# A change to a kernel

A Trainium2 kernel in raw Bass. Each change is traced through the code before it is run; then its result is given, and at the end why.

## The kernel

This version passes the check below. Parts that the changes do not touch are left out, as marked.

~~~python
from contextlib import ExitStack
import concourse.bass as bass
from concourse import mybir
F32 = mybir.dt.float32
ALU = mybir.AluOpType
ACT = mybir.ActivationFunctionType
AX = mybir.AxisListType
P = 128
class Turn:
    def __init__(self, bank, full, free, turn):
        self.bank, self.full, self.free = bank, full, free
        self.before, self.after = turn, turn + 1
class Banks:
    def __init__(self, banks, fulls, frees):
        self.places = list(zip(banks, fulls, frees))
        self.taken, self.at = 0, {}
    def take(self, name):
        turn, b = divmod(self.taken, len(self.places))
        self.taken += 1
        self.at[name] = Turn(*self.places[b], turn)
        return self.at[name]
class Passed:
    def __init__(self, eng):
        self.eng, self.values = eng, {}
    def wait_ge(self, sem, value):
        if self.values.get(id(sem), 0) < value:
            self.eng.wait_ge(sem, value)
            self.values[id(sem)] = value
class Steps:
    def __init__(self, gen, steps, first, final):
        self.gen, self.steps, self.first, self.final, self.done = gen, steps, first, final, 0
    def at(self, moment):
        if not self.first <= moment <= self.final:
            return
        upto = (moment - self.first + 1) * self.steps // (self.final - self.first + 1)
        while self.done < upto:
            next(self.gen, None)
            self.done += 1
        if moment == self.final:
            for _ in self.gen:
                pass
class Halves:
    def __init__(self, gen, count, first, final):
        self.gen, self.count, self.first, self.final, self.done = gen, count, first, final, 0
    def at(self, moment):
        while self.done < self.count and self.done * (self.final - self.first) < self.count * (moment - self.first):
            next(self.gen)
            self.done += 1
    def rest(self):
        while self.done < self.count:
            next(self.gen)
            self.done += 1
def build(nc, d, out):
    NB, T, H = d["L0_attn_x"].shape
    INNER = d["L0_attn_W_dt"].shape[0]
    NS = d["L0_attn_A_log"].shape[1]
    E, I, _ = d["L0_ffn_gate_proj"].shape
    NMOD = 6
    TT, HK, DK = T // P, H // P, INNER // P
    BC = 2 * NS
    NGRP, GRP = 4, E // 4
    EPS = 1e-5
    NEG, TAKEN = -3.0e38, 1.0e38
    NEAR = 2e-38
    NU = 2 * NS
    NG = NB * NU
    RING, AHEAD = 5, 2
    SUMS, LATER = 4, NS // 2 - 2
    B_RING, C_RING, W_RING = 4, 3, 2
    B_LEAD, C_LEAD = 3, 2
    HB = 2
    FAR = 1e30
    SLOWEST = 1e-25
    MOE_RING = 2
    EXPERTS_AT = (38, 131)
    EP = E // 2
    LAST_EXPERTS_AT = (37, 136)
    HALVES = 4 * (E + 1)
    EARLY = 4
    ACT_LAG, DVE_LAG, POOL_LAG, SP_LAG = 1, 2, 3, 2
    TAIL = 14
    HT = T // 2
    W2 = 2 * H
    ROUTE_V = 18
    assert I == P and DK == 4 and TT * H == 2 * T
    ctx = ExitStack()
    with ctx:
        def sb(name, shape, dt=F32):
            return ctx.enter_context(nc.sbuf_tensor(name, shape, dt))
        def sem(name):
            return ctx.enter_context(nc.semaphore(name))
# ... lines 92 to 110 left out
        xt = sb("xt", [P, 2, TT, H])
# ... lines 112 to 114 left out
        ga_row = sb("ga_row", [P, H])
        gb_row = sb("gb_row", [P, H])
        mod_col = sb("mod_col", [P, 2 * HK])
        xb = sb("xb", [P, DK + 2, T])
# ... lines 119 to 132 left out
        w_all = sb("w_all", [P, W_RING, 2, HT])
        sums = sb("sums", [P, TT])
        squares = sb("squares", [P, TT])
        nmean = sb("nmean", [P, TT])
# ... lines 137 to 158 left out
        wmod = ring[:, 0:2 * NMOD * H].rearrange("p (k n) -> p k n", k=2)
        stage = [xt[:, q, :, :].rearrange("p t h -> p (t h)") for q in range(2)] + [
            act[:, :, :, :].rearrange("p r j t -> p (r j t)")]
        c_t = dtx[:, 0, 0:2 * NB].rearrange("p (k b) -> p k b", k=2)
# ... lines 163 to 167 left out
        mbank = ctx.enter_context(nc.psum_tensor("mbank", [P, T], F32))
        hbank = [ctx.enter_context(nc.psum_tensor(f"hbank{k}", [P, 2, T], F32)) for k in range(HB)]
        wbank = [ctx.enter_context(nc.psum_tensor(f"wbank{k}", [P, T], F32)) for k in range(3)]
        mod_dram = nc.dram_tensor("mod_scratch", (NB, NMOD * H), F32, kind="Internal").ap()
        bc_dram = nc.dram_tensor("bc_scratch", (NB, BC, T), F32, kind="Internal").ap()
        w_dram = nc.dram_tensor("w_scratch", (NB, E, T), F32, kind="Internal").ap()
        weights_in, mod_w_in, stage_in = sem("weights_in"), sem("mod_w_in"), [sem(f"stage{k}_in") for k in range(3)]
        x_in, res_in, mods_in = sem("x_in"), sem("res_in"), sem("mods_in")
        ga_in, gb_in, cols_in = sem("ga_in"), sem("gb_in"), sem("cols_in")
        mod_out, row_out = sem("mod_out"), sem("row_out")
        consts = sem("consts")
        scaled_w, a_exp, c_act, c_dve, mod_act, mod_dve = (
            sem(n) for n in ("scaled_w", "a_exp", "c_act", "c_dve", "mod_act", "mod_dve"))
        norm_a, norm_p, normed, conv_act, conv_v, silu_act = (
            sem(n) for n in ("norm_a", "norm_p", "normed", "conv_act", "conv_v", "silu_act"))
        soft_act, dtx_made, dt_cut = sem("soft_act"), sem("dtx_made"), sem("dt_cut")
        gate_act, bc_made, bc_out, w_made, w_stored = (
            sem(n) for n in ("gate_act", "bc_made", "bc_out", "w_made", "w_stored"))
        b_in, c_in = [sem(f"b{k}_in") for k in range(B_RING)], [sem(f"c{k}_in") for k in range(C_RING)]
        w_loaded = [sem(f"w{k}_loaded") for k in range(W_RING)]
        proj_v, route_v, route_act = sem("proj_v"), sem("route_v"), sem("route_act")
        rnorm_a, rnorm_p, rnormed = sem("rnorm_a"), sem("rnorm_p"), sem("rnormed")
        driven, decayed, scanned, c_scaled, added = (
            sem(n) for n in ("driven", "decayed", "scanned", "c_scaled", "added"))
        summed = [sem(f"summed{k}") for k in range(2)]
        etanhed, weighted, down_done, moe_v, moe_out = (
            sem(n) for n in ("etanhed", "weighted", "down_done", "moe_v", "moe_out"))
        work = Banks(wbank, [sem(f"work{k}_full") for k in range(3)], [sem(f"work{k}_free") for k in range(3)])
        chunks = []
        for q in range(0, E, 4):
            chunks.append((d["L0_ffn_gate_proj"][q:q + 4].rearrange("e i h -> i e h"), gate_t[:, q:q + 4, :, :], False))
            chunks.append((d["L0_ffn_up_proj"][q:q + 4].rearrange("e i h -> i e h"), up_t[:, q:q + 4, :, :], False))
            chunks.append((d["L0_ffn_down_proj"][q:q + 4].rearrange("e (k h) i -> h e k i", h=P),
                           down_t[:, q:q + 4, :], True))
        stage_loads = [4 if split else 1 for _, _, split in chunks]
        def staged(n):
            return 16 * sum(stage_loads[k] for k in range(n % 3, n + 1, 3))
        def x1_ready(need, row):
            for h in range(2):
                t = work.at["proj", row, h]
                need.wait_ge(t.free, t.after)
        def xb_ready(need, row):
            t = work.at["conv", row, DK - 1]
            need.wait_ge(t.free, t.after)
        def unit_freed(need, g):
            p, u = divmod(g, NS)
            if u < 4:
                need.wait_ge(added, 2 * p + u // 2 + 1)
            else:
                need.wait_ge(summed[u % 2], 16 * (LATER * p + (u - 4) // 2 + 1))
        def xb_at(row, q):
            return q if q < 2 else 2 + (q - 2) + 2 * (row % 2)
        def streams(slot, stage):
            behind, coming = slot - 1, slot + 1
            plan = [] if slot else [("chunks", 0, 2 * (len(chunks) - EARLY), 4, 40)]
            if behind >= 0:
                plan += [("mix1", behind, 4, 6, 9), ("load_res", behind, 1, 12, 12), ("load_gb", behind, 1, 55, 58),
                         ("project", behind, 4, 13, 18), ("stats", behind, 5, 20, 26),
                         ("turn", behind, 4, 28, 28), ("pick", behind, 5, 30, 32), ("weigh", behind, 2, 36, 37)]
            plan += [("step_sizes1", slot, 9, 1, 7), ("load_ga", slot, 1, 44, 54), ("gates", slot, 9, 34, 42),
                     ("mix0", slot, 4, 54, 62)]
            if coming < NB:
                plan += [("load_x", coming, 1, 25, 31), ("norms", coming, 12, 31, 45), ("turn_in", coming, 2, 54, 55),
                         ("silu_first", coming, 6, 57, 60), ("silu_last", coming, 6, 61, 65),
                         ("rows_bc", coming, 3, 81, 83),
                         ("step_sizes0", coming, 9, 73, 81)]
            return [Steps(stage[name](row), n, first, final) for name, row, n, first, final in plan if name in stage]
        def first_row(stage, begun=None):
            for name in ("load_x", "norms", "turn_in", "silu_first", "silu_last", "rows_bc", "step_sizes0"):
                if name in stage:
                    for _ in begun if begun and name == "norms" else stage[name](0):
                        pass
        def last_streams(stage):
            last = NB - 1
            plan = [("load_res", last, 1, 7, 13), ("mix1", last, 4, 5, 5), ("project", last, 4, 6, 6),
                    ("stats", last, 5, 6, 8), ("turn", last, 4, 12, 13), ("load_gb", last, 1, 14, 26),
                    ("pick", last, 5, 11, 11), ("weigh", last, 2, 24, 25)]
            return [Steps(stage[name](row), n, first, final) for name, row, n, first, final in plan if name in stage]
        def experts_of(row, gen):
            return Halves(gen(row), HALVES, *EXPERTS_AT) if 0 <= row < NB else None
        def experts_at(older, young, moment):
            if older:
                older.at(moment + 3 * NU)
            if young:
                young.at(moment)
        SMALL_LOADS = [(c_t[:, k, :], d["L0_c"][:, k * P:(k + 1) * P].rearrange("b p -> p b")) for k in range(2)]
        SMALL_LOADS += [(wmod, d["L0_wmod"].rearrange("(k p) n -> p k n", p=P))]
        N_MOD_LOADS = len(SMALL_LOADS)
        SMALL_LOADS += [(w_in[:, :, :], d["L0_attn_W_in"].rearrange("(k p) n -> p k n", p=P)),
                        (w_dt[:, :, :], d["L0_attn_W_dt"].rearrange("(k p) n -> p k n", p=P))]
        SMALL_LOADS += [(w_bc[:, :, 0:NS], d["L0_attn_W_B"].rearrange("(k p) n -> p k n", p=P)),
# ... lines 259 to 264 left out
        SMALL_LOADS += [(dst[:, :], d["L0_attn_" + src].rearrange("(k p) -> p k", p=P))
                        for dst, src in ((conv_b, "conv_b"), (b_dt, "b_dt"), (d_par, "D_param"),
                                         (n_scale, "norm_scale"), (n_bias, "norm_bias"))]
        SMALL_LOADS += [(choice_bias[:, :], d["L0_ffn_e_bias"].rearrange("(a e) -> a e", a=1).to_broadcast([P, E]))]
        N_LOADS = len(SMALL_LOADS) - N_MOD_LOADS
        ctx.enter_context(nc.allow_non_contiguous_dma(reason="small vectors onto partitions"))
        block = ctx.enter_context(nc.Block())
        @block.tensor
        def _(eng):
            need = Passed(eng)
            def fill(name):
                t = work.take(name)
                if t.before:
                    need.wait_ge(t.free, t.before)
                return t
            def transposes(name, src, width, full):
                t = work.at[name]
                for q in range(TT):
                    m = eng.transpose(t.bank[0:width, q * P:(q + 1) * P], src(q), ident[:, :])
                m.then_inc(full, 1)
            def turn_in(row):
                for k in range(HK):
                    t = fill(("xn", row, k))
                    need.wait_ge(normed, 2 * row + 2)
                    transposes(("xn", row, k), lambda q: z2[:, q, k * P:(k + 1) * P], P, t.full)
                    yield
            def silu_inputs(row, pair):
                xn = work.at["xn", row, HK - 1]
                for q in (2 * pair, 2 * pair + 1):
                    t = fill(("conv", row, q))
                    need.wait_ge(xn.free, xn.after)
                    for k in range(HK):
                        m = eng.matmul(t.bank[:, :], w_in[:, k, q * P:(q + 1) * P], xn_t[:, k, :],
                                       start=k == 0, stop=k == HK - 1)
                    m.then_inc(t.full, 1)
                    yield
                    yield
                    yield
            def step_sizes(row, pair):
                for m_ in (2 * pair, 2 * pair + 1):
                    t = fill(("dt", row, m_))
                    xb_ready(need, row)
                    for k in range(DK):
                        m = eng.matmul(t.bank[:, :], w_dt[:, k, m_ * P:(m_ + 1) * P], xb[:, xb_at(row, k), :],
                                       start=k == 0, stop=k == DK - 1)
                    m.then_inc(t.full, 1)
                    yield
                    yield
                    yield
            def rows_bc(row):
                t = fill(("bc", row))
                xb_ready(need, row)
                for k in range(DK):
                    m = eng.matmul(t.bank[0:BC, :], w_bc[:, k, :], xb[:, xb_at(row, k), :], start=k == 0,
                                   stop=k == DK - 1)
                m.then_inc(t.full, 1)
                yield
                yield
                yield
            def gates(row):
                xn = work.at["xn", row, HK - 1]
                for q in range(DK):
                    t = fill(("gate", row, q))
                    need.wait_ge(xn.free, xn.after)
                    for k in range(HK):
                        m = eng.matmul(t.bank[:, :], w_in[:, k, (DK + q) * P:(DK + q + 1) * P], xn_t[:, k, :],
                                       start=k == 0, stop=k == HK - 1)
                    m.then_inc(t.full, 1)
                    yield
                    yield
            def project(row):
                for h in range(2):
                    t = fill(("proj", row, h))
# ... lines 338 to 348 left out
                    yield
            def turn(row):
                for k in range(HK):
                    t = fill(("h2", row, k))
# ... lines 353 to 365 left out
            def weigh(row):
                t = fill(("w", row))
                need.wait_ge(route_v, ROUTE_V * (row + 1))
                transposes(("w", row), lambda q: w_tok[:, q, :], E, t.full)
                yield
                yield
            def turn_chunks():
                for n in range(len(chunks)):
                    for half in range(2):
                        t = fill(("turned", n, half))
                        need.wait_ge(stage_in[n % 3], staged(n))
                        for c in range(4):
                            m = eng.transpose(t.bank[:, c * P:(c + 1) * P],
                                              stage[n % 3][:, (4 * half + c) * P:(4 * half + c + 1) * P], ident[:, :])
                        m.then_inc(t.full, 1)
                        yield
            def experts(row):
# ... lines 383 to 386 left out
                for s in range(E + 1):
# ... lines 388 to 399 left out
                    for j in range(2):
                        if s:
                            h, first = divmod(s - 1, EP)
                            e = 2 * first + j
                            need.wait_ge(weighted, n)
                            if e == 0 and 2 * row + h:
                                need.wait_ge(moe_out, 2 * row + h)
                            for u in range(TT // 2):
                                m = eng.matmul(mbank[:, u * H:(u + 1) * H],
                                               act[:, (n - 1) % MOE_RING, j, u * P:(u + 1) * P], down_t[:, e, :],
                                               start=(e == 0 and u == 0), stop=(e == E - 1), skip_group_check=True)
                            if j:
                                m.then_inc(down_done, 1)
                        yield
            def mix(row, pair):
# ... lines 415 to 463 left out
        def _(eng):
            need = Passed(eng)
            def silu_inputs(row, pair):
                for q in (2 * pair, 2 * pair + 1):
# ... lines 468 to 470 left out
                    eng.scalar_tensor_tensor(out=cv[:, 1:T], in0=t.bank[:, 0:T - 1], scalar=conv_w[:, q, 0:1],
                                             in1=cv[:, 1:T], op0=ALU.mult, op1=ALU.add).then_inc(conv_v, 1)
                    need.wait_ge(conv_v, 2 * n - 1)
                    eng.scalar_tensor_tensor(out=cv[:, 0:T - 1], in0=t.bank[:, 1:T], scalar=conv_w[:, q, 2:3],
                                             in1=cv[:, 0:T - 1], op0=ALU.mult, op1=ALU.add).then_inc(conv_v, 1)
                    yield
                    yield
# ... lines 478 to 484 left out
            def step_sizes(row, q):
                for m_ in (2 * q, 2 * q + 1):
                    t = work.at["dt", row, m_]
                    yield
                    need.wait_ge(soft_act, 4 * (DK * row + m_ + 1))
                    eng.tensor_tensor(dt[:, m_, :], dt[:, m_, :], t.bank[:, :], ALU.add).then_inc(t.free, 1)
                    yield
                    yield
            def gates(row):
                for q in range(DK):
                    t = work.at["gate", row, q]
                    need.wait_ge(gate_act, DK * row + q + 1)
                    eng.scalar_tensor_tensor(out=gz[:, q, :], in0=gz[:, q, :], scalar=1.0, in1=t.bank[:, :],
                                             op0=ALU.add, op1=ALU.mult).then_inc(t.free, 1)
                    yield
                    yield
            def project(row):
                for h in range(2):
                    t, n = work.at["proj", row, h], 2 * row + h + 1
# ... lines 504 to 511 left out
                    eng.tensor_tensor(xt[:, row % 2, tiles, :], rows, xt[:, row % 2, tiles, :],
                                      ALU.add).then_inc(t.free, 1)
                    yield
                    yield
            def pick(row):
# ... lines 517 to 521 left out
                eng.scalar_tensor_tensor(out=r_ch[:, :, :], in0=tanhs, scalar=0.5, in1=bias, op0=ALU.mult,
                                         op1=ALU.add).then_inc(route_v, 1)
                eng.tensor_scalar(r_s[:, :, :], tanhs, 1.0, None, ALU.add).then_inc(route_v, 1)
                need.wait_ge(route_v, at + 2)
                eng.scalar_tensor_tensor(out=tanhs, in0=tanhs, scalar=0.5, in1=bias, op0=ALU.mult,
                                         op1=ALU.add).then_inc(route_v, 1)
                members = r_ch[:, :, :].rearrange("p t (g m) -> p (t g) m", m=GRP)
                banked = t.bank[:, 0:TT * E].rearrange("p (g m) -> p g m", m=GRP)
                g_bank, cnt = t.bank[:, 160:176], t.bank[:, 176:192]
                before = t.bank[:, 192:256].rearrange("p (t j i) -> p t j i", t=TT, j=NGRP)
                need.wait_ge(route_v, at + 3)
                eng.tensor_tensor(r_two[:, :, 0:3], banked[:, :, 0:3], members[:, :, 1:4], ALU.add).then_inc(route_v, 1)
                eng.tensor_tensor(r_two[:, :, 3:5], banked[:, :, 0:2], members[:, :, 2:4], ALU.add).then_inc(route_v, 1)
                eng.tensor_tensor(r_two[:, :, 5:6], banked[:, :, 0:1], members[:, :, 3:4], ALU.add).then_inc(route_v, 1)
                need.wait_ge(route_v, at + 6)
                eng.tensor_reduce(r_g[:, :], r_two[:, :, :], AX.X, ALU.max).then_inc(route_v, 1)
# ... lines 538 to 540 left out
                g = r_g[:, :].rearrange("p (t g) -> p t g", g=NGRP)
                this = g.rearrange("p t (g a) -> p t g a", a=1).to_broadcast([P, TT, NGRP, NGRP])
                other = g_bank.rearrange("p (t g) -> p t g", g=NGRP).rearrange("p t (a g) -> p t a g", a=1).to_broadcast([P, TT, NGRP, NGRP])
                low = lower[:, :, :].rearrange("p (a j) i -> p a j i", a=1).to_broadcast([P, TT, NGRP, NGRP])
                need.wait_ge(route_v, at + 5)
                eng.tensor_tensor(before, other, this, ALU.subtract).then_inc(route_v, 1)
# ... lines 547 to 549 left out
                eng.tensor_reduce(cnt, before.rearrange("p t j i -> p (t j) i"), AX.X,
                                  ALU.add).then_inc(route_v, 1)
                need.wait_ge(route_v, at + 8)
                eng.scalar_tensor_tensor(
                    out=r_tmp[:, :, 0:E].rearrange("p t (g m) -> p t g m", m=GRP),
                    in0=cnt.rearrange("p (t g a) -> p t g a", t=TT, a=1).to_broadcast([P, TT, NGRP, GRP]),
                    scalar=1.5, in1=members.rearrange("p (t g) m -> p t g m", t=TT), op0=ALU.is_lt,
                    op1=ALU.mult).then_inc(t.free, 1)
# ... lines 558 to 572 left out
                need.wait_ge(route_v, at + 13)
                eng.tensor_reduce(r_den[:, :], r_w[:, :, :], AX.X, ALU.add).then_inc(route_v, 1)
                need.wait_ge(route_v, at + 14)
                eng.reciprocal(r_rec[:, :], r_den[:, :]).then_inc(route_v, 1)
                need.wait_ge(route_v, at + 15)
                eng.tensor_tensor(w_tok[:, :, :], r_w[:, :, 0:E], r_rec[:, :].rearrange(
                    "p (t a) -> p t a", a=1).to_broadcast([P, TT, E]), ALU.mult).then_inc(route_v, 1)
                assert at + 16 == ROUTE_V * (row + 1)
                yield
            def experts(row):
                for s in range(E + 1):
                    n = E * row + s
                    a = act[:, n % MOE_RING, :, :].rearrange("p j t -> p (j t)")
                    if s < E:
                        t = work.at["gates2", row, s]
                        need.wait_ge(etanhed, n + 1)
                        eng.scalar_tensor_tensor(out=a, in0=etanh[:, :], scalar=1.0, in1=t.bank[:, :], op0=ALU.add,
                                                 op1=ALU.mult).then_inc(t.free, 1)
                    yield
                    if s < E:
                        g, t = t, work.at["ups2", row, s]
                        need.wait_ge(t.full, t.after)
                        need.wait_ge(g.free, g.after)
                        eng.tensor_tensor(a, a, t.bank[:, :], ALU.mult).then_inc(t.free, 1)
                    yield
                    yield
                    if s in (EP, E):
                        h = s // EP - 1
                        tiles = slice(h * TT // 2, (h + 1) * TT // 2)
                        need.wait_ge(down_done, n)
                        need.wait_ge(gb_in, 16 * (row + 1))
                        sums = mbank[:, :].rearrange("p (t h) -> p t h", h=H)
                        eng.tensor_tensor(sums, sums, gb_row[:, :].rearrange("p (a h) -> p a h", a=1).to_broadcast(
                            [P, TT // 2, H]), ALU.mult).then_inc(moe_v, 1)
                        need.wait_ge(moe_v, 2 * row + h + 1)
                        eng.tensor_tensor(xt[:, row % 2, tiles, :], sums, xt[:, row % 2, tiles, :],
                                          ALU.add).then_inc(moe_out, 1)
                    yield
            def scan(g):
                need.wait_ge(driven, g + 1)
                need.wait_ge(decayed, 2 * g + 2)
                h = hbank[g % HB][:, :, :].rearrange("p a t -> p (a t)")
                eng.tensor_tensor_scan(h, h, unit[:, g % RING, :, :].rearrange("p a t -> p (a t)"), 0.0, ALU.mult,
                                       ALU.add).then_inc(scanned, 1)
            def times_c(g):
                s = g % C_RING
                need.wait_ge(c_in[s], 16 * (g // C_RING + 1))
                need.wait_ge(scanned, g + 1)
                eng.tensor_tensor(unit[:, g % RING, :, :], hbank[g % HB][:, :, :],
                                  c_bc[:, s:s + 1, :].to_broadcast([P, 2, T]), ALU.mult).then_inc(c_scaled, 1)
            def mix(row, pair):
                for q in (2 * pair, 2 * pair + 1):
                    t = work.at["y", row, q]
                    need.wait_ge(t.full, t.after)
                    eng.tensor_tensor(gz[:, q, :], gz[:, q, :], t.bank[:, :], ALU.mult).then_inc(t.free, 1)
                    yield
                    yield
            def turn_chunks():
                for n, (_, dst, split) in enumerate(chunks):
                    yield
                    t = work.at["turned", n, 1]
                    o = dst[:, 2:4, :].rearrange("p e h -> p (e h)") if split else dst[:, 2:4, :, :].rearrange(
                        "p e k i -> p (e k i)")
                    need.wait_ge(t.full, t.after)
                    eng.tensor_scalar(o, t.bank[:, :], 0.5 if split else 1.0, None, ALU.mult).then_inc(t.free, 1)
                    yield
            need.wait_ge(c_act, 1)
            eng.scalar_tensor_tensor(out=c_si, in0=c_th, scalar=1.0, in1=c_t, op0=ALU.add,
                                     op1=ALU.mult).then_inc(c_dve, 1)
            need.wait_ge(c_dve, 1)
# ... lines 643 to 650 left out
            for q in (1, 4):
                eng.tensor_scalar(modr[:, q * H:(q + 1) * H], modr[:, q * H:(q + 1) * H], 1.0, None, ALU.add)
            for n, q in enumerate((2, 5)):
                row = modr[:, q * H:(q + 1) * H]
# ... lines 655 to 657 left out
                need.wait_ge(mod_dve, 3 * n + 2)
                eng.scalar_tensor_tensor(out=row, in0=gsgn, scalar=-1.0, in1=gabs, op0=ALU.add,
                                         op1=ALU.mult).then_inc(mod_dve, 1)
            need.wait_ge(weights_in, 16 * N_LOADS)
            eng.tensor_scalar(conv_w[:, :, :], conv_w[:, :, :], 0.5, None, ALU.mult).then_inc(scaled_w, 1)
            eng.tensor_scalar(conv_b[:, :], conv_b[:, :], 0.5, None, ALU.mult).then_inc(scaled_w, 1)
            eng.tensor_scalar(w_out[:, :, :], w_out[:, :, :], 0.5, None, ALU.mult).then_inc(scaled_w, 1)
            eng.tensor_scalar(choice_bias[:, :], choice_bias[:, :], 0.5, None, ALU.add).then_inc(scaled_w, 1)
            need.wait_ge(consts, 2)
            for m_ in range(DK):
# ... lines 668 to 672 left out
            for _ in range(2 * EARLY):
                next(turning)
            stage_of = {"silu_first": lambda r: silu_inputs(r, 0),
                        "silu_last": lambda r: silu_inputs(r, 1), "gates": gates,
                        "step_sizes0": lambda r: step_sizes(r, 0), "step_sizes1": lambda r: step_sizes(r, 1),
                        "mix0": lambda r: mix(r, 0), "mix1": lambda r: mix(r, 1),
                        "project": project, "pick": pick, "chunks": lambda r: turning}
            first_row(stage_of)
            older = None
            for slot in range(NB + 1):
                run = slot < NB
                beside = streams(slot, stage_of) if run else last_streams(stage_of)
                young = experts_of(slot - 1, experts) if run else Halves(
                    experts(NB - 1), HALVES, *LAST_EXPERTS_AT)
# ... lines 687 to 703 left out
        def _(eng):
            need = Passed(eng)
            def row_sums(src, out, done):
                for q in range(TT):
                    i = eng.activation(src[:, q, :], src[:, q, :], ACT.Identity, accum_out=out[:, q:q + 1])
                i.then_inc(done, 1)
            def row_squares(src, mean, out, done, at):
                for q in range(TT):
                    if q >= 2:
                        need.wait_ge(done, at + q - 1)
                    eng.activation(z2[:, q % 2, :], src[:, q, :], ACT.Square, bias=mean[:, q:q + 1],
                                   accum_out=out[:, q:q + 1]).then_inc(done, 1)
            def norm_apply(src, dst, scale, bias, done):
                for q in range(TT):
                    i = eng.activation(dst[:, q, :], src[:, q, :], ACT.Identity, bias=bias[:, q:q + 1],
                                       scale=scale[:, q:q + 1])
                i.then_inc(done, 1)
# ... lines 721 to 751 left out
            def turn_in(row):
                for k in range(HK):
                    t = work.at["xn", row, k]
                    need.wait_ge(t.full, t.after)
                    eng.activation(xn_t[:, k, :], t.bank[:, :], ACT.Identity, bias=n_bias[:, k:k + 1],
                                   scale=n_scale[:, k:k + 1]).then_inc(t.free, 1)
                    yield
# ... lines 759 to 773 left out
            def step_sizes(row, q):
                for m_ in (2 * q, 2 * q + 1):
# ... lines 776 to 788 left out
                    yield
            def rows_bc(row):
                t = work.at["bc", row]
                need.wait_ge(t.full, t.after)
                if row >= 2:
                    need.wait_ge(w_stored, 16 * (row - 1))
                elif row:
                    need.wait_ge(bc_out, 16 * row)
                eng.activation(rows_out[:, :], t.bank[0:BC, :], ACT.Copy).then_inc(t.free, 1)
                yield
                yield
                yield
            def gates(row):
                for q in range(DK):
                    t = work.at["gate", row, q]
                    need.wait_ge(t.full, t.after)
                    if row:
                        p = work.at["proj", row - 1, 1]
                        need.wait_ge(p.full, p.after)
                    eng.activation(gz[:, q, :], t.bank[:, :], ACT.Tanh, scale=0.5).then_inc(gate_act, 1)
                    yield
                    yield
            def stats(row):
                x1_ready(need, row)
                xb_ready(need, min(row + 1, NB - 1))
# ... lines 814 to 823 left out
                yield
            def turn(row):
                for k in range(HK):
                    t = work.at["h2", row, k]
# ... lines 828 to 841 left out
            def weigh(row):
                t = work.at["w", row]
                need.wait_ge(t.full, t.after)
                need.wait_ge(bc_out, 16 * (min(row + 1, NB - 1) + 1))
                eng.activation(rows_out[0:E, :], t.bank[0:E, :], ACT.Copy).then_inc(t.free, 1)
                yield
                yield
            def experts(row):
                for s in range(E + 1):
                    if s < E:
                        t = work.at["gates2", row, s]
                        need.wait_ge(t.full, t.after)
                        if E * row + s:
                            used = work.at["gates2", *divmod(E * row + s - 1, E)]
                            need.wait_ge(used.free, used.after)
                        eng.activation(etanh[:, :], t.bank[:, :], ACT.Tanh, scale=0.5).then_inc(etanhed, 1)
                    for _ in range(4):
                        yield
            def decay(i):
                g, a = i // 2, i % 2
                q, n = g % NU // NS, g % NS
                need.wait_ge(dt_cut, g // NS + 1)
                if g >= HB:
                    need.wait_ge(c_scaled, g - HB + 1)
                eng.activation(hbank[g % HB][:, a, :], dt[:, 2 * q + a, :], ACT.Exp,
                               scale=a_neg[:, 2 * q + a, n:n + 1]).then_inc(decayed, 1)
            def turn_chunks():
                for n, (_, dst, split) in enumerate(chunks):
                    t = work.at["turned", n, 0]
                    o = dst[:, 0:2, :].rearrange("p e h -> p (e h)") if split else dst[:, 0:2, :, :].rearrange(
                        "p e k i -> p (e k i)")
                    need.wait_ge(t.full, t.after)
                    eng.activation(o, t.bank[:, :], ACT.Copy, scale=0.5 if split else 1.0).then_inc(t.free, 1)
                    yield
                    yield
# ... lines 877 to 921 left out
        def _(eng):
            need = Passed(eng)
            def row_means(total, mean, made):
                eng.tensor_scalar(mean[:, :], total[:, :], -1.0 / H, None, ALU.mult).then_inc(made[0], 1)
            def row_scales(total, var_eps, mean, scale, bias, made):
                eng.tensor_scalar(var_eps[:, :], total[:, :], 1.0 / H, EPS, ALU.mult, ALU.add).then_inc(made[0], 1)
                need.wait_ge(made[0], made[1] + 1)
                eng.tensor_tensor(scale[:, :], var_eps[:, :], minus_half[:, :], ALU.pow).then_inc(made[0], 1)
                need.wait_ge(made[0], made[1] + 2)
                eng.tensor_tensor(bias[:, :], mean[:, :], scale[:, :], ALU.mult).then_inc(made[0], 1)
            def norms(row):
                need.wait_ge(norm_a, 10 * row + 1)
                row_means(sums, nmean, (norm_p, 10 * row))
                yield
                yield
# ... lines 937 to 942 left out
                h = ht[:, row % 2, :, :]
                eng.tensor_tensor(h, h, mod_row[:, 1:2, :].to_broadcast([P, TT, H]), ALU.mult).then_inc(norm_p, 1)
                need.wait_ge(norm_p, 10 * row + 5)
                eng.tensor_tensor(h, h, mod_row[:, 0:1, :].to_broadcast([P, TT, H]), ALU.add).then_inc(norm_p, 1)
                yield
                yield
                yield
                need.wait_ge(norm_a, 10 * row + 6)
                row_means(sums, nmean, (norm_p, 10 * row + 6))
                yield
                yield
# ... lines 954 to 958 left out
            def step_sizes(row, q):
                pair = slice(2 * q, 2 * q + 2)
                for _ in range(8):
                    yield
# ... lines 963 to 970 left out
                yield
            def stats(row):
                need.wait_ge(rnorm_a, 5 * row + 1)
                row_means(sums2, nmean2, (rnorm_p, 4 * row))
                yield
                yield
                need.wait_ge(rnorm_a, 5 * row + 5)
                row_scales(squares2, ve2, nmean2, rstd2, shift2, (rnorm_p, 4 * row + 1))
                yield
                yield
                yield
            def experts(row):
                for s in range(E + 1):
                    yield
                    if s < E:
                        n, t = E * row + s, work.at["ups2", row, s]
                        a = act[:, n % MOE_RING, :, :]
                        need.wait_ge(t.free, t.after)
                        need.wait_ge(w_loaded[n % W_RING], 16 * (n // W_RING + 1))
                        eng.tensor_tensor(a, a, w_all[:, n % W_RING, :, :], ALU.mult).then_inc(weighted, 1)
                    yield
                    yield
                    yield
            def drive(g):
                row, q, s = g // NU, g % NU // NS, g % B_RING
                need.wait_ge(b_in[s], 16 * (g // B_RING + 1))
                need.wait_ge(dtx_made, 2 * row + q + 1)
                u = g - RING
                if u >= 0:
                    unit_freed(need, u)
                eng.tensor_tensor(unit[:, g % RING, :, :], dtx[:, 2 * q:2 * q + 2, :],
                                  b_bc[:, s:s + 1, :].to_broadcast([P, 2, T]), ALU.mult).then_inc(driven, 1)
            def add(g):
                p, u = divmod(g, NS)
                if u in (0, 2):
                    return
                need.wait_ge(c_scaled, g + 1)
                k = u // 2 if u < 4 else u % 2
                o = gsum[:, (2 * p + k) % SUMS, :, :]
                if u < 4:
# ... lines 1011 to 1014 left out
                    eng.tensor_tensor(o, unit[:, (g - 1) % RING, :, :], unit[:, g % RING, :, :],
                                      ALU.add).then_inc(added, 1)
                else:
                    if u < 6:
                        need.wait_ge(added, 2 * p + 2)
                    else:
                        need.wait_ge(summed[k], 16 * (LATER * p + (u - 6) // 2 + 1))
                    eng.dma_start(o, unit[:, g % RING, :, :], accum_op=ALU.add).then_inc(summed[k], 16)
            eng.memset(ident[:, :], 0.0).then_inc(consts, 1)
            need.wait_ge(consts, 1)
# ... lines 1025 to 1033 left out
            need.wait_ge(consts, 7)
            stage_of = {"norms": norms, "step_sizes0": lambda r: step_sizes(r, 0),
                        "step_sizes1": lambda r: step_sizes(r, 1), "stats": stats}
            first_row(stage_of)
            for g in range(AHEAD):
                drive(g)
            older = None
            for slot in range(NB + 1):
                run = slot < NB
                beside = streams(slot, stage_of) if run else last_streams(stage_of)
                young = experts_of(slot - 1, experts) if run else Halves(
                    experts(NB - 1), HALVES, *LAST_EXPERTS_AT)
                for k in range(NU if run else TAIL):
                    g = slot * NU + k
                    for part in range(3):
# ... lines 1049 to 1051 left out
                        if part == 1:
                            if g and (run or k == 0):
                                add(g - 1)
                        if part == 2 and g + AHEAD < NG:
                            drive(g + AHEAD)
# ... lines 1057 to 1063 left out
        def _(eng):
            need = Passed(eng)
            def load_x(row):
                if row >= 2:
                    t = work.at["proj", row - 2, 1]
                    need.wait_ge(t.full, t.after)
                if row:
                    eng.dma_start(ht[:, row % 2, :, :], d["L0_attn_x"][row].rearrange("(t p) h -> p t h", p=P)).then_inc(
                        x_in, 16)
                if row >= 2:
                    t = work.at["h2", row - 2, HK - 1]
                    need.wait_ge(t.full, t.after)
                elif row:
                    xb_ready(need, row - 1)
                eng.dma_start(conv[:, 1, :], mod_dram[row:row + 1, 0:2 * H].to_broadcast([P, 2 * H])).then_inc(
                    mods_in, 16)
                yield
            def load_res(row):
                if row >= 2:
                    need.wait_ge(row_out, 16 * (row - 1))
                else:
                    t = work.at["turned", len(chunks) - 1, 1]
                    need.wait_ge(t.full, t.after)
                eng.dma_start(xt[:, row % 2, :, :], d["L0_attn_x"][row].rearrange("(t p) h -> p t h", p=P)).then_inc(
                    res_in, 16)
                yield
            def load_ga(row):
                if row:
                    x1_ready(need, row - 1)
                eng.dma_start(ga_row[:, :], mod_dram[row:row + 1, 2 * H:3 * H].to_broadcast([P, H])).then_inc(ga_in, 16)
                yield
            def load_cols(row):
                if row:
                    t = work.at["h2", row - 1, HK - 1]
                    need.wait_ge(t.free, t.after)
                eng.dma_start(mod_col[:, :], mod_dram[row:row + 1, 3 * H:5 * H].rearrange(
                    "b (q p) -> p (b q)", p=P)).then_inc(cols_in, 16)
            def load_gb(row):
                if row:
                    need.wait_ge(moe_out, 2 * row)
                eng.dma_start(gb_row[:, :], mod_dram[row:row + 1, 5 * H:6 * H].to_broadcast([P, H])).then_inc(gb_in, 16)
                yield
            def rows_bc(row):
                yield
                t = work.at["bc", row]
                need.wait_ge(t.free, t.after)
                eng.dma_start(bc_dram[row], rows_out[:, :]).then_inc(bc_out, 16)
                yield
                yield
            def weigh(row):
                yield
                t = work.at["w", row]
                need.wait_ge(t.free, t.after)
                eng.dma_start(w_dram[row], rows_out[0:E, :]).then_inc(w_stored, 16)
                yield
            def load_b(g):
                need.wait_ge(bc_out, 16 * (g // NU + 1))
                if g >= B_RING:
                    need.wait_ge(driven, g - B_RING + 1)
                eng.dma_start(b_bc[:, g % B_RING, :], bc_dram[g // NU, g % NS:g % NS + 1, :].to_broadcast(
                    [P, T])).then_inc(b_in[g % B_RING], 16)
            def load_c(g):
                need.wait_ge(bc_out, 16 * (g // NU + 1))
                if g >= C_RING:
                    need.wait_ge(c_scaled, g - C_RING + 1)
                eng.dma_start(c_bc[:, g % C_RING, :], bc_dram[g // NU, NS + g % NS:NS + g % NS + 1, :].to_broadcast(
                    [P, T])).then_inc(c_in[g % C_RING], 16)
            def load_w(row, s):
                n, (h, first) = E * row + s, divmod(s, EP)
                need.wait_ge(w_stored, 16 * (row + 1))
                if n >= W_RING:
                    need.wait_ge(weighted, n - W_RING + 1)
                eng.dma_start(w_all[:, n % W_RING, :, :], w_dram[row:row + 1, 2 * first:2 * first + 2,
                                                                 h * HT:(h + 1) * HT].to_broadcast(
                    [P, 2, HT])).then_inc(w_loaded[n % W_RING], 16)
            def experts(row):
                for s in range(E + 1):
                    if s == 0:
                        load_w(row, 0)
                    if s < E - 1:
                        load_w(row, s + 1)
                    yield
                    yield
                    yield
                    if s == E:
                        need.wait_ge(moe_out, 2 * (row + 1))
                        eng.dma_start(out[row].rearrange("(t p) h -> p t h", p=P),
                                      xt[:, row % 2, :, :]).then_inc(row_out, 16)
                    yield
            def load_chunk(n):
                src, _, split = chunks[n]
                if n >= 3:
                    t = work.at["turned", n - 3, 1]
                    need.wait_ge(t.full, t.after)
                if split:
                    tgt = stage[n % 3].rearrange("p (e k i) -> p e k i", e=4, k=HK)
                    for q in range(4):
                        eng.dma_start(tgt[:, q], src[:, q]).then_inc(stage_in[n % 3], 16)
                else:
                    eng.dma_start(stage[n % 3].rearrange("p (e h) -> p e h", e=4), src).then_inc(stage_in[n % 3], 16)
            def turn_chunks():
                for n in range(len(chunks)):
                    yield
                    yield
                    if n + 3 < len(chunks):
                        load_chunk(n + 3)
            for dst, src in SMALL_LOADS[:N_MOD_LOADS]:
                eng.dma_start(dst, src).then_inc(mod_w_in, 16)
            eng.dma_start(ht[:, 0, :, :], d["L0_attn_x"][0].rearrange("(t p) h -> p t h", p=P)).then_inc(x_in, 16)
            for dst, src in SMALL_LOADS[N_MOD_LOADS:]:
                eng.dma_start(dst, src).then_inc(weights_in, 16)
            for n in range(3):
                load_chunk(n)
            need.wait_ge(mod_dve, 6)
            eng.dma_start(mod_dram, modr[:, 0:NMOD * H]).then_inc(mod_out, 16)
            turning = turn_chunks()
            for _ in range(2 * EARLY):
                next(turning)
            need.wait_ge(mod_out, 16)
            stage_of = {"load_x": load_x, "load_res": load_res, "load_ga": load_ga, "load_gb": load_gb, "rows_bc": rows_bc,
                        "weigh": weigh, "chunks": lambda r: turning}
            first_row({"load_x": load_x})
            first_row({"rows_bc": rows_bc})
            for g in range(B_LEAD):
                load_b(g)
            for g in range(C_LEAD):
                load_c(g)
            older = None
            for slot in range(NB):
                if slot:
                    load_cols(slot - 1)
                beside = streams(slot, stage_of)
                young = experts_of(slot - 1, experts)
                for moment in range(3 * NU):
                    g = slot * NU + moment // 3
                    if moment % 3 == 2 and g + B_LEAD < NG:
                        load_b(g + B_LEAD)
                    if moment % 3 == 2 and g + C_LEAD < NG:
                        load_c(g + C_LEAD)
                    experts_at(older, young, moment - SP_LAG)
                    for s in beside:
                        s.at(moment - SP_LAG)
                older = young
            load_cols(NB - 1)
            beside = last_streams(stage_of)
            young = Halves(experts(NB - 1), HALVES, *(at + 6 for at in LAST_EXPERTS_AT))
            for moment in range(3 * TAIL):
                experts_at(older, young, moment - SP_LAG)
                for s in beside:
                    s.at(moment - SP_LAG)
            older = young
            older.rest()
            need.wait_ge(row_out, 16 * NB)
_INS = ['L0_attn_x', 'L0_attn_norm_scale', 'L0_attn_norm_bias', 'L0_attn_W_in', 'L0_attn_conv_w', 'L0_attn_conv_b',
        'L0_attn_W_dt', 'L0_attn_b_dt', 'L0_attn_A_log', 'L0_attn_D_param', 'L0_attn_W_B', 'L0_attn_W_C',
        'L0_attn_W_out', 'L0_ffn_gate_weight', 'L0_ffn_e_bias', 'L0_ffn_gate_proj', 'L0_ffn_up_proj',
        'L0_ffn_down_proj', 'L0_c', 'L0_wmod']
def kernel(**inputs):
    import numpy as _np
    import concourse.bacc as _bacc
    from concourse import mybir as _mybir
    from concourse.bass_utils import run_bass_kernel_spmd as _run
    nc = _bacc.Bacc("TRN2", target_bir_lowering=False, num_devices=1)
    arrays, aps = {}, {}
    for name in _INS:
        a = _np.ascontiguousarray(inputs[name])
        arrays[f"in_{name}_dram"] = a
        aps[name] = nc.dram_tensor(f"in_{name}_dram", a.shape, _mybir.dt.from_np(a.dtype), kind="ExternalInput").ap()
    shape = inputs["L0_attn_x"].shape
    out = nc.dram_tensor("out_0_dram", shape, _mybir.dt.float32, kind="ExternalOutput").ap()
# ... lines 1234 to 1237 left out
~~~

## The check

Each version is built for the chip and then run in the instruction-level simulator with its race detector on. The run must end, and the outputs must be finite and agree with the reference within bounds. A version can fail by a data race, a semaphore race, a deadlock, NaN or inf, wrong values, a read of memory that it has not written, or a refusal by the build. The simulator fills memory that was never written with NaN and refuses most reads of bytes that still belong to an earlier tile.

## Change 1, to the kernel above

~~~diff
--- before.py
+++ after.py
@@ -190,8 +190,8 @@
         driven, decayed, scanned, c_scaled, added = (
             sem(n) for n in ("driven", "decayed", "scanned", "c_scaled", "added"))
         summed = [sem(f"summed{k}") for k in range(2)]
-        etanhed, weighted, down_done, moe_v, moe_out = (
-            sem(n) for n in ("etanhed", "weighted", "down_done", "moe_v", "moe_out"))
+        etanhed, weighted, down_done, moe_out, x1_out = (
+            sem(n) for n in ("etanhed", "weighted", "down_done", "moe_out", "x1_out"))
         work = Banks(wbank, [sem(f"work{k}_full") for k in range(3)], [sem(f"work{k}_free") for k in range(3)])
         chunks = []
         for q in range(0, E, 4):
@@ -222,7 +222,7 @@
             plan = [] if slot else [("chunks", 0, 2 * (len(chunks) - EARLY), 4, 40)]
             if behind >= 0:
                 plan += [("mix1", behind, 4, 6, 9), ("load_res", behind, 1, 12, 12), ("load_gb", behind, 1, 55, 58),
-                         ("project", behind, 4, 13, 18), ("stats", behind, 5, 20, 26),
+                         ("project", behind, 4, 13, 18), ("stats", behind, 5, 20, 26), ("store_x1", behind, 1, 27, 27),
                          ("turn", behind, 4, 28, 28), ("pick", behind, 5, 30, 32), ("weigh", behind, 2, 36, 37)]
             plan += [("step_sizes1", slot, 9, 1, 7), ("load_ga", slot, 1, 44, 54), ("gates", slot, 9, 34, 42),
                      ("mix0", slot, 4, 54, 62)]
@@ -240,7 +240,7 @@
         def last_streams(stage):
             last = NB - 1
             plan = [("load_res", last, 1, 7, 13), ("mix1", last, 4, 5, 5), ("project", last, 4, 6, 6),
-                    ("stats", last, 5, 6, 8), ("turn", last, 4, 12, 13), ("load_gb", last, 1, 14, 26),
+                    ("stats", last, 5, 6, 8), ("store_x1", last, 1, 14, 15), ("turn", last, 4, 12, 13), ("load_gb", last, 1, 14, 26),
                     ("pick", last, 5, 11, 11), ("weigh", last, 2, 24, 25)]
             return [Steps(stage[name](row), n, first, final) for name, row, n, first, final in plan if name in stage]
         def experts_of(row, gen):
@@ -602,11 +602,9 @@
                         need.wait_ge(down_done, n)
                         need.wait_ge(gb_in, 16 * (row + 1))
                         sums = mbank[:, :].rearrange("p (t h) -> p t h", h=H)
-                        eng.tensor_tensor(sums, sums, gb_row[:, :].rearrange("p (a h) -> p a h", a=1).to_broadcast(
-                            [P, TT // 2, H]), ALU.mult).then_inc(moe_v, 1)
-                        need.wait_ge(moe_v, 2 * row + h + 1)
-                        eng.tensor_tensor(xt[:, row % 2, tiles, :], sums, xt[:, row % 2, tiles, :],
-                                          ALU.add).then_inc(moe_out, 1)
+                        need.wait_ge(x1_out, 16 * (row + 1))
+                        eng.tensor_tensor(xt[:, row % 2, tiles, :], sums, gb_row[:, :].rearrange(
+                            "p (a h) -> p a h", a=1).to_broadcast([P, TT // 2, H]), ALU.mult).then_inc(moe_out, 1)
                     yield
             def scan(g):
                 need.wait_ge(driven, g + 1)
@@ -990,6 +988,13 @@
                         eng.tensor_tensor(a, a, w_all[:, n % W_RING, :, :], ALU.mult).then_inc(weighted, 1)
                     yield
                     yield
+                    for h in range(2):
+                        if s == (EP + 1, E)[h]:
+                            tiles = slice(h * TT // 2, (h + 1) * TT // 2)
+                            need.wait_ge(moe_out, 2 * row + h + 1)
+                            need.wait_ge(x1_out, 16 * (row + 1))
+                            eng.dma_start(out[row].rearrange("(t p) h -> p t h", p=P)[:, tiles, :],
+                                          xt[:, row % 2, tiles, :], accum_op=ALU.add).then_inc(row_out, 16)
                     yield
             def drive(g):
                 row, q, s = g // NU, g % NU // NS, g % B_RING
@@ -1080,7 +1085,7 @@
                 yield
             def load_res(row):
                 if row >= 2:
-                    need.wait_ge(row_out, 16 * (row - 1))
+                    need.wait_ge(row_out, 32 * (row - 1))
                 else:
                     t = work.at["turned", len(chunks) - 1, 1]
                     need.wait_ge(t.full, t.after)
@@ -1098,6 +1103,10 @@
                     need.wait_ge(t.free, t.after)
                 eng.dma_start(mod_col[:, :], mod_dram[row:row + 1, 3 * H:5 * H].rearrange(
                     "b (q p) -> p (b q)", p=P)).then_inc(cols_in, 16)
+            def store_x1(row):
+                need.wait_ge(rnorm_a, 5 * row + 1)
+                eng.dma_start(out[row].rearrange("(t p) h -> p t h", p=P), xt[:, row % 2, :, :]).then_inc(x1_out, 16)
+                yield
             def load_gb(row):
                 if row:
                     need.wait_ge(moe_out, 2 * row)
@@ -1145,10 +1154,6 @@
                     yield
                     yield
                     yield
-                    if s == E:
-                        need.wait_ge(moe_out, 2 * (row + 1))
-                        eng.dma_start(out[row].rearrange("(t p) h -> p t h", p=P),
-                                      xt[:, row % 2, :, :]).then_inc(row_out, 16)
                     yield
             def load_chunk(n):
                 src, _, split = chunks[n]
@@ -1180,7 +1185,7 @@
             for _ in range(2 * EARLY):
                 next(turning)
             need.wait_ge(mod_out, 16)
-            stage_of = {"load_x": load_x, "load_res": load_res, "load_ga": load_ga, "load_gb": load_gb, "rows_bc": rows_bc,
+            stage_of = {"load_x": load_x, "load_res": load_res, "load_ga": load_ga, "load_gb": load_gb, "store_x1": store_x1, "rows_bc": rows_bc,
                         "weigh": weigh, "chunks": lambda r: turning}
             first_row({"load_x": load_x})
             first_row({"rows_bc": rows_bc})
@@ -1213,7 +1218,7 @@
                     s.at(moment - SP_LAG)
             older = young
             older.rest()
-            need.wait_ge(row_out, 16 * NB)
+            need.wait_ge(row_out, 32 * NB)
 _INS = ['L0_attn_x', 'L0_attn_norm_scale', 'L0_attn_norm_bias', 'L0_attn_W_in', 'L0_attn_conv_w', 'L0_attn_conv_b',
         'L0_attn_W_dt', 'L0_attn_b_dt', 'L0_attn_A_log', 'L0_attn_D_param', 'L0_attn_W_B', 'L0_attn_W_C',
         'L0_attn_W_out', 'L0_ffn_gate_weight', 'L0_ffn_e_bias', 'L0_ffn_gate_proj', 'L0_ffn_up_proj',
~~~

### Trace

1. The hunks, in order.
   - Semaphore names: `moe_v` goes, `x1_out` comes.
   - `streams`: `("store_x1", behind, 1, 27, 27)`. `last_streams`: `("store_x1", last, 1, 14, 15)`.
   - Vector `experts`: two ops on `mbank`, `gb_row` and `xt` become one product written to `xt`, with a wait on `x1_out`.
   - Pool `experts`: two accumulating DMAs per row from `xt` halves into `out[row]`, each adding 16 to `row_out`.
   - SP `load_res`: the wait becomes `32 * (row - 1)`.
   - SP `store_x1`: `xt` to `out[row]`, adding 16 to `x1_out`.
   - SP `experts`: the final store is gone. `stage_of` gains `store_x1`. The last wait is `32 * NB`.

2. Sizes. `GRP = E // 4` and slices `1:4` of `members` give E = 16 and EP = 8. The bank slice 192:256 shaped `(t j i)` with NGRP 4 gives TT = 4 and T = 512, and `TT * H == 2 * T` gives H = 256. The plans reach moment 83, so the hand counts below use NS = 16, which means NU = 32 and 96 moments a slot. HALVES is 68. NB is not printed, but `if row >= 2` occurs in several stages, so the count assumes at least three rows.

3. Is `moe_v` still read? Both printed uses are inside the replaced vector lines. The name has no other printed use, so this closes.

4. Does `store_x1` read finished x1? It waits `rnorm_a >= 5 * row + 1`. `stats` is partly left out. Its printed start is `x1_ready(need, row)`, which waits for both `proj` turns freed, and each is freed by the vector add into `xt`. `row_sums` writes its source in place and increments only on the fourth activation; Pool's waits at `5 * row + 1` and `5 * row + 5` fit one sum increment and four square increments. ScalarE's queue is strict FIFO by the Trainium skill's PSUM page, so the in-place writes precede that value. The unseen stats lines are not relied on beyond this count.

5. Does the vector overwrite `xt` too early? It now waits `x1_out >= 16 * (row + 1)`, the whole increment of that row's store. Could row+1's store fill the count? `store_x1(row + 1)` needs `rnorm_a` of row+1, which needs `project(row + 1)` on the vector at moments 13 to 18 of the following slot. The first-half wait of row is earlier in vector program order, around moment 86 of the preceding slot. Hence x1 increments stay in row order, and this wait is clean.

6. Operands of the new product: `sums` is PSUM and `gb_row` is SBUF, so one PSUM input; the output is SBUF fp32. All start at partition 0. Legal. The next group's matmuls still wait `moe_out`, which now comes from the product that reads `mbank`, so the bank is released by its last reader. `gb_row` is reloaded on `moe_out >= 2 * row`, also still right.

7. The accumulating DMA is issued from Pool, where the Trainium skill's DMA page places accumulate. The destination is an HBM slice, fully written by `store_x1` before it: Pool waits `x1_out >= 16 * (row + 1)`. The two halves touch disjoint tiles. The warning about an accumulate beside another access of the same bytes is met by that wait. The sum is x1 plus gated MoE, the same value as before.

8. Does Pool block for ever? Half 0 is at s = 9 and waits `moe_out >= 2 * row + 1`. The vector gives it at s = 8 after `down_done >= 16 * row + 8`, which needs `weighted` up to that count, issued by Pool at s = 0 to 7. Half 1 at s = 16 waits `2 * row + 2`, fed by `weighted` from s = 15. Neither needs a later Pool instruction of the experts stream, and the vector's scans ahead of it have drives issued AHEAD units before. No cycle is found.

9. Does SP block for ever in `store_x1`? In slot work it runs at moment 27 + 2, after `load_res` at 14 and after B and C loads three and two units ahead of the current unit. Stats starts at moment 21 plus the ACT lag. In the tail, one step over 14 to 15 gives 1 // 2 = 0 at 14 and 2 // 2 = 1 at 15, so the store is issued once, after `load_res(last)`. No cycle is found.

10. The `row_out` counts. Old order: row r-1's store was on SP in the second half of the next slot's experts, after `load_res(r)` had waited for row r-2 on the same queue. So never two stores whose increments mixed. New order is the question: can any later increment meet `need.wait_ge(row_out, 32 * (row - 1))`?

11. Run it. In `Halves.at`, half 0 is emitted on next number 40, when 39 * 93 < 68 * (m - 38), giving m = 92. Half 1 is next number 68, giving m = 130, which is moment 34 of the following slot.
    - Row 0, half 0: slot 1, moment 92. Row 0, half 1: slot 2, moment 34.
    - Row 1, half 0: slot 2, moment 92. Row 1, half 1: slot 3, moment 34.
    - `load_res(2)`: slot 3, moment 12 plus lag, waits `row_out >= 32`.

12. The intended 32 is both halves of row 0. Row 1 half 0 has been issued by Pool before that wait in the plan, on the same semaphore. Its conditions are `moe_out >= 3` and `x1_out >= 32`. Does either imply that row 0 half 1 has landed? `moe_out` 3 comes from the vector after `down_done` and `x1_out`; row 1's x1 comes from `load_res(1)`, whose branch is `row < 2` and waits only for chunk turns. No printed line makes Pool, the vector or SP wait for `row_out` before slot 3.

13. Does the Pool queue order the two DMAs? The DMA page says that two DMAs through one engine or queue are not ordered in completion, and that two in flight on one semaphore can fill each other's count. So 16 from row 0 half 0 plus increments from row 0 half 1 and row 1 half 0 can reach 32 while row 0 half 1 is still reading `xt[:, 0]`. `load_res(2)` would then overwrite that tile. The distance in time makes actual overlap unlikely, but nothing orders it.

14. Is row 1 half 1 also in the mix? It needs `moe_out` 4, which the vector emits after `project(2)`, and that needs row 2's residual load. So it follows the wait. The final `32 * NB` counts every increment and is sound.

15. Forecast. The data path, operand rules and deadlock checks close. What remains is `load_res` from row 2 on: its wait for 32 can be met by row 1 half 0 in place of row 0 half 1. That is present in the ordering on every schedule, with the overwrite of `xt` only a possible consequence, so a semaphore race should be reported first. The residual doubts are NB and the left-out Pool lines.

Verdict before the run: it fails with a semaphore race (chance of passing: 20 in 100).

### Result

The version passed the check.

## Why change 1 passed

A near version failed with a data race:

~~~text
RaceCondition: Single-core race (core 0)
READ(xt) without proper synchronization with prior op WRITE(xt) which is Activation instruction #205, but this READ is only synchronized with Activation instructions through #204. The current op is SDMA packets on HWDGE queue of SP (qSPDynamicHW) engines 0,1,2,3,4,5,6,7,8,9,10,11,12,13,14,15 (#141 on engine 0).
Prior Instruction I-12538 : ACT Activation wait:S[work1_free]>=20 out=[dt.float32@xt_set:[[2048, 128], [1, 256]], dt.float32@sums2_set:[[4, 128], [1, 1]]] in=[dt.float32@xt_set:[[2048, 128], [1, 256]], 0, 1, 0] func=ActivationFunctionType.Identity 
[cut]
~~~

From that version to this one:

~~~diff
--- before.py
+++ after.py
@@ -241,5 +241,5 @@
             last = NB - 1
             plan = [("load_res", last, 1, 7, 13), ("mix1", last, 4, 5, 5), ("project", last, 4, 6, 6),
-                    ("stats", last, 5, 6, 8), ("store_x1", last, 1, 11, 11), ("turn", last, 4, 12, 13), ("load_gb", last, 1, 14, 26),
+                    ("stats", last, 5, 6, 8), ("store_x1", last, 1, 14, 15), ("turn", last, 4, 12, 13), ("load_gb", last, 1, 14, 26),
                     ("pick", last, 5, 11, 11), ("weigh", last, 2, 24, 25)]
             return [Steps(stage[name](row), n, first, final) for name, row, n, first, final in plan if name in stage]
@@ -1105,5 +1105,5 @@
                     "b (q p) -> p (b q)", p=P)).then_inc(cols_in, 16)
             def store_x1(row):
-                x1_ready(need, row)
+                need.wait_ge(rnorm_a, 5 * row + 1)
                 eng.dma_start(out[row].rearrange("(t p) h -> p t h", p=P), xt[:, row % 2, :, :]).then_inc(x1_out, 16)
                 yield
~~~

The riskiest new access is SP's store of `xt[:, row % 2, :, :]` to `out[row]`. The sums in `stats` are ScalarE activations that read `xt` and write it back in place, so x1 is rewritten after the vector's add. The near version's `store_x1` waited with `x1_ready(need, row)`, which covers only the vector's `t.free`. Its message names the pair: the store's READ of `xt` against Activation #205, an `Identity` writing `xt_set` and `sums2_set`, where the store was synchronized only through #204.

The passing version waits `need.wait_ge(rnorm_a, 5 * row + 1)`. In the code, `row_sums` puts `i.then_inc(done, 1)` on the last of its activations, and Pool uses the same value before `row_means(sums2, ...)`. ScalarE's queue is strict FIFO (skill page), so that value covers all four writes. The tail entry also moved, from 11, 11 to 14, 15; the message does not test that move.

Later accesses are ordered by the full store: the vector's product and Pool's `accum_op=ALU.add` DMAs both wait `x1_out` at `16 * (row + 1)`. The two DMAs of a row write disjoint tiles of `out[row]`. With `moe_v` gone, the one product reads `mbank` and writes `xt`, so `moe_out` still follows the last reader of the bank.

On a chip. No chip run of this version is shown, and a pass in the simulator leaves that open.

The trace in hindsight. Steps 12, 13 and 15 went wrong; step 14 holds. Step 2's "the count assumes at least three rows" is an assumption and is marked as one; NB is not printed. The pass shows no reported race on `load_res`'s `need.wait_ge(row_out, 32 * (row - 1))`. If NB is 2, that branch is never built, and the only wait on `row_out` is `32 * NB`, which needs every increment. If NB is three or more, the printed Pool code still orders the two DMAs, with the trace's NS = 16. Between row 0 half 1 and row 1 half 0, `add` issues further accumulating DMAs on the same Pool queue and waits for their full counts on `summed[k]`. By the DMA page, all 16 engines post an increment for a DMA issued from Pool, and each increment lands only after that engine's earlier writes. So row 0 half 1 has landed, and `row_out` stands at 32, before row 1 half 0 is issued. Step 12 looked only for a wait on `row_out`, step 13's "nothing orders it" missed this chain, and step 15 called the fault present "on every schedule". Which of the two cases ran is not shown.

Step 4 reached the deciding wait and closed it correctly. Step 10's old-order reasoning does not bear on the verdict. Step 9's tail arithmetic is right: 0 at moment 14, 1 at 15.

To carry over. When a DMA is added that reads a buffer, wait for the last in-place writer of it, here ScalarE's sums pass, not only for the engine that produced the value; and before calling a count shared by two Pool DMAs a fault, look between them for a full wait on another DMA issued later on the same Pool queue than the first.
